# A change to a kernel

A Trainium2 kernel in raw Bass. Each change is traced through the code before it is run; then its result is given, and at the end why.

## The inputs

From the reference program:

~~~python
kernel_name = 'mk_decoder_postln_d1_seqx_r4_b5c017'
~~~

The reference program's inputs, by name, type and shape:

~~~text
x: float32 [16, 256, 512]
ctx_512: float32 [16, 256, 128]
L0_attn_Wq: float32 [512, 512]
L0_attn_bq: float32 [512]
L0_attn_Wk: float32 [512, 512]
L0_attn_bk: float32 [512]
L0_attn_Wv: float32 [512, 512]
L0_attn_bv: float32 [512]
L0_attn_Wo: float32 [512, 512]
L0_attn_bo: float32 [512]
L0_ffn_w_gate: float32 [2048, 512]
L0_ffn_w_up: float32 [2048, 512]
L0_ffn_w_down: float32 [512, 2048]
~~~

## The kernel

This version passes the check below. Parts that the changes do not touch are left out, as marked.

~~~python
from contextlib import ExitStack
import concourse.bass as bass
from concourse import mybir
ALU = mybir.AluOpType
ACT = mybir.ActivationFunctionType
F32 = mybir.dt.float32
BF16 = mybir.dt.bfloat16
FP8 = mybir.dt.float8e4
AX_X = mybir.AxisListType.X
P = 128
EPS = 1e-5
MAGIC = 1.5 * 2.0 ** 23
class Signal:
    def __init__(self, sem, per_batch, unit=1, credit=0):
        self.sem, self.per_batch, self.unit, self.credit = sem, per_batch, unit, credit
    def value(self, n, k):
        return n * (self.per_batch * self.unit) + (k + self.credit) * self.unit
def after(eng, signal, n, k=None):
    v = signal.value(n, signal.per_batch if k is None else k)
    if v > 0:
        eng.wait_ge(signal.sem, v)
def decoder_layer(nc, x, ctx, wq, bq, wk, bk, wv, bv, wo, bo, w_gate, w_up, w_down, hadamard, identity, out):
    B, L, D = x.shape
    T, DK = ctx.shape[1:]
    F = w_gate.shape[0]
    DC, FC = D // P, F // P
    LT, TT = L // P, T // P
    HD = 16
    NH, NG = D // HD, DK // HD
    GQ = NH // NG
    LIN_SCALE = float(32) ** -0.5
    SLOT = 1024
# ... lines 33 to 42 stand in the diff
            return stack.enter_context(nc.sbuf_tensor(name, shape, dt))
        def sem(name):
            return stack.enter_context(nc.semaphore(name))
        def signal(name, per_batch, unit=1, credit=0):
            return Signal(sem(name), per_batch, unit, credit)
        psum = stack.enter_context(nc.psum_tensor("psum", [P, 4, SLOT], F32))
        ident = sb("ident", [P, P])
        ident16 = sb("ident16", [P, P], BF16)
        had = sb("had", [P, P])
        magic = sb("magic", [P, 1])
# ... lines 53 to 59 stand in the diff
        gateT = sb("gateT", [P, DC, F], FP8)
        upT = sb("upT", [P, DC, F], FP8)
        downT = sb("downT", [P, FC, D], FP8)
        absum = sb("absum", [P, 16])
        abtot = sb("abtot", [P, 3])
        wscale = sb("wscale", [P, 3])
        wthr = sb("wthr", [P, 3])
        wnthr = sb("wnthr", [P, 3])
        x_in = sb("x_in", [P, LT, D])
        y1 = sb("y1", [P, 2, LT, D])
        c_in = sb("c_in", [P, TT, DK])
        work = sb("work", [P, 4, DC * L])
        xT, phiq = (work[:, i, :].rearrange("p (c l) -> p c l", c=DC) for i in (0, 3))
        elu, kv = (work[:, i, :].rearrange("p (t d) -> p t d", t=LT) for i in (1, 2))
        qp = [work[:, 1, 0:512].bitcast(BF16).rearrange("p (c l) -> p c l", c=DC),
              work[:, 1, 512:1024].bitcast(BF16).rearrange("p (c l) -> p c l", c=DC),
              work[:, 3, 0:512].bitcast(BF16).rearrange("p (c l) -> p c l", c=DC)]
# ... lines 77 to 89 stand in the diff
        attn_mem = sb("attn_mem", [P, 8192])
        qst = attn_mem[:, 0:4096].bitcast(BF16).rearrange("p (h l) -> p h l", h=NH)
        prob = attn_mem[:, 4096:8192].rearrange("p (g t s) -> p g t s", g=2, t=TT)
        mneg = sb("mneg", [P, 2, LT, NH // 2])
        mp = sb("mp", [NH // 2, 2, 2, L], BF16)
        rden = sb("rden", [P, LT, NH // 2])
        r2 = sb("r2", [P, LT, D])
        y2 = sb("y2", [P, LT, D])
        gstats = sb("gstats", [P, LT, 6])
        gmv = sb("gmv", [P, LT, 2])
        gvare = sb("gvare", [P, LT])
        grstd = sb("grstd", [P, LT])
        fstats = sb("fstats", [P, LT, 6])
        fmv = sb("fmv", [P, LT, 2])
# ... lines 104 to 121 left out
        r3 = sb("r3", [P, LT, D])
        ones = r3[:, 0, 0:P]
        q_dram = nc.dram_tensor("q_dram", (2, 3, D, L), BF16, kind="Internal").ap()
# ... lines 125 to 127 left out
        orders = {
            "sp": """c_store.0-3 t_load.2-2 t_load.0-1 x_fetch x_split-1 x_stack.0-1 c_store.1-3 x_stack.1-1 s_mT.0-1 t_load.1-1
                s_mT.1-1""",
            "pe": """s_pv.7-3/1 x_load-1/0 s_out.1-3/2 t_sum.2-3/1 x_split-2/3 t_quarter.1.3-3/2 t_quarter.2.0-3/2 x_k.0-1/1
                t_quarter.2.1-3/0 t_quarter.2.2-3/2 t_quarter.2.3-3/0 t_sum.0-2/0 x_k.1-1 x_kst.0-2/3 d_hT-3/0 d_hx-3/2
                x_v.0-1/0 x_v.1-1 d_qx-3/1 s_max.0-2/2 s_max.1-2/3 t_quarter.0.0-2/1 s_max.2-2/0 c_gate.0-3/1 s_max.3-2/2
# ... lines 134 to 165 left out
        def unit_of(name, args):
# ... lines 167 to 174 left out
            return {"x_load": "xT", "x_c": "S", "x_split": "y1T", "d_hT": "hT", "d_hx": "hx", "d_qx": "qxT"}.get(name)
        steps_of, slot_of, fills = {}, {}, []
        for engine, text in orders.items():
# ... lines 178 to 196 left out
        reader = {}
        owner = {}
        def region(u):
            return psum[:, place[u][0], :]
        def fill_begins(pe, u, n):
            slot = place[u][0]
            if slot in owner:
                batch, v = owner[slot]
                after(pe, reader[v][0], batch, reader[v][1])
            owner[slot] = (n, u)
        def fill_ends(mm, u):
            mm.then_inc(filled[chain[u], place[u][0]].sem, 1)
        def unit_filled(eng, u, n):
            slot, k = place[u]
            after(eng, filled[chain[u], slot], n, k + 1)
        consts_in = sem("consts_in")
        consts_set = sem("consts_set")
        bias_step = sem("bias_step")
        bias_set = sem("bias_set")
        raw_in = [sem(f"raw_in{m}") for m in range(4)]
        ff_in = [signal(f"ff_in{m}", 1, 16) for m in range(3)]
        sums_step = signal("sums_step", 6)
        scale_made = signal("scale_made", 6)
        lower_made = [signal(f"lower_made{k}", 6) for k in range(2)]
        tern_made = signal("tern_made", 12)
        square_filled = sem("square_filled")
        square_read = {"act": sem("square_read_act"), "dve": sem("square_read_dve")}
        wscale_made = signal("wscale_made", 3)
        weights_made = signal("weights_made", 12)
# ... lines 226 to 233 stand in the diff
        kv_made = signal("kv_made", 1)
        phiq_made = signal("phiq_made", 1)
# ... lines 236 to 241 stand in the diff
        q2_made = signal("q2_made", 1)
        q_out = [signal(f"q{i}_out", 1, 16) for i in range(3)]
        q_stacked = [signal(f"q_stacked{h}", 6, 16) for h in range(2)]
        neg_max = signal("neg_max", 16)
        m0_made = [signal(f"m0_made{h}", 1) for h in range(2)]
        m1_made = [signal(f"m1_made{h}", 1) for h in range(2)]
        m_stacked = [signal(f"m_stacked{h}", 2, 16) for h in range(2)]
        exp_made = signal("exp_made", 2 * NG)
        OT_made = signal("OT_made", NG)
        norm_step = [signal(f"norm_step{h}", 2) for h in range(2)]
        r2_made = signal("r2_made", 2)
        ln2 = signal("ln2", 5)
        rstd2 = signal("rstd2", 1)
# ... lines 255 to 263 left out
        d_made = signal("d_made", 4)
        fly = [signal(f"fly{t}", 8) for t in range(LT)]
        dT_made = signal("dT_made", 4)
        hd_made = signal("hd_made", 4)
        dscale = signal("dscale", 10)
        hd_round = signal("hd_round", 4)
        qd_made = signal("qd_made", 4)
        qdT_made = signal("qdT_made", 2)
        ln3 = signal("ln3", 8)
        rstd3 = signal("rstd3", 2)
        y3_made = signal("y3_made", 2)
        stored = [signal(f"stored{t}", 1, 16) for t in range(LT)]
        reader.update({"xT": (xT_made, 1), "K": (phik_made, 1), "V": (kv_made, 1), "Q": (phiq_made, 1),
# ... lines 277 to 283 stand in the diff
        reader.update({f"scores{u}": (exp_made, u + 1) for u in range(2 * NG)})
        reader.update({f"pv{g}": (OT_made, g + 1) for g in range(NG)})
        reader.update({f"gate{j}": (sil_made, j + 1) for j in range(4)})
        reader.update({f"up{j}": (d_made, j + 1) for j in range(4)})
        reader.update({f"dT{t}{'ab'[k]}": (dT_made, 2 * t + k + 1) for t in range(LT) for k in range(2)})
        reader.update({f"H{t}{'ab'[k]}": (hd_made, 2 * t + k + 1) for t in range(LT) for k in range(2)})
        reader.update({f"q{t}": (qdT_made, t + 1) for t in range(LT)})
        reader.update({f"dn{t}": (ln3, 4 * t + 1) for t in range(LT)})
        block = stack.enter_context(nc.Block())
        def all_batches(engine, w):
            steps = w.steps()
            for i in range(-LEAD, B + LEAD):
                for off, name, args in steps_of[engine]:
# ... lines 297 to 300 left out
        def _(sp):
            for m, w in enumerate((wq, wk, wv, wo)):
                sp.dma_start(raw_sq[m], w.rearrange("(t p) d -> p t d", p=P)).then_inc(raw_in[m], 16)
                if m == 0:
                    sp.dma_start(ident[:, :], identity).then_inc(consts_in, 16)
                    sp.dma_start(had[:, :], hadamard).then_inc(consts_in, 16)
                    for j, b in enumerate((bk, bv, bq, bo)):
                        sp.dma_start(braw[3 * j:3 * j + 3], b.rearrange("(o d) -> o d", o=1).broadcast_to([3, D]))\
# ... lines 309 to 317 left out
            class Sync:
# ... lines 319 to 326 left out
                def x_fetch(self, n):
# ... lines 328 to 330 left out
                    after(sp, k_parts, n - 1)
                    after(sp, v_made, n - 1)
                    load_context(n)
                def x_stack(self, n, h):
                    after(sp, exp_made, n - 1, 8 * (h + 1))
                    for part, blocks in enumerate(((0, 3, 5), (1, 4), (2,))):
                        after(sp, q_out[part], n)
                        for b in blocks:
                            sp.dma_start(qst[b * HD:(b + 1) * HD, 16 * h:16 * h + 16, :],
                                         q_dram[n % 2, part, 256 * h:256 * h + 256].rearrange("(h d) l -> d h l", d=HD))\
                                .then_inc(q_stacked[h].sem, 16)
                def x_split(self, n):
                    after(sp, q_stacked[0], n - 2)
                    after(sp, q_stacked[1], n - 2)
# ... lines 345 to 348 left out
                def s_mT(self, n, h):
                    after(sp, m0_made[h], n)
                    sp.dma_start(qst[KR:KR + 1, 16 * h:16 * h + 16, :], mp[:, h, 0, :]).then_inc(m_stacked[h].sem, 16)
                    after(sp, m1_made[h], n)
                    sp.dma_start(qst[KR + 1:KR + 2, 16 * h:16 * h + 16, :], mp[:, h, 1, :])\
                        .then_inc(m_stacked[h].sem, 16)
                def c_store(self, n, t):
                    after(sp, y3_made, n, t + 1)
                    sp.dma_start(out[n].rearrange("(t p) d -> p t d", p=P)[:, t, :], r3[:, t, :])\
                        .then_inc(stored[t].sem, 16)
            all_batches("sp", Sync())
            for t in range(LT):
                after(sp, stored[t], B - 1)
# ... lines 362 to 367 stand in the diff
                m, k = divmod(i, 2)
                if i >= 4:
                    pe.wait_ge(square_read[("act", "dve")[i % 2]], i // 2 - 1)
                pe.wait_ge(raw_in[m], 16)
                for dc in range(DC):
                    for e in range(2):
                        last = tr(psum[:, i % 4, (2 * dc + e) * P:(2 * dc + e + 1) * P],
                                  raw_sq[m][:, 2 * k + e, dc * P:(dc + 1) * P], ident[:, :])
                last.then_inc(square_filled, 1)
            for who in ("act", "dve"):
                pe.wait_ge(square_read[who], 4)
            class Tensor:
                def steps(self):
# ... lines 381 to 387 left out
                def t_sum(self, n, m):
# ... lines 389 to 391 left out
                    fill_ends(mm(region(u)[:, 0:1], ones, abtot[:, m:m + 1], start=True, stop=True), u)
                def t_quarter(self, n, m, k):
                    u = f"quarter{m}{k}"
                    fill_begins(pe, u, n)
                    pe.wait_ge(tern_made.sem, 4 * m + k + 1)
                    o = region(u).bitcast(BF16).rearrange("p (a b t) -> p a b t", a=4, b=4)
                    src = tern[k % 2].rearrange("p (b a t) -> p a b t", a=4, b=4)
                    for a in range(4):
                        for b in range(4):
                            last = tr(o[:, a, b, :], src[:, a, b, :], ident16[:, :])
                    fill_ends(last, u)
                def x_kst(self, n, h):
                    u = f"kst{h}"
                    fill_begins(pe, u, n)
                    after(pe, k_parts, n)
# ... lines 407 to 413 stand in the diff
                    after(pe, x_loaded, n)
                    o = region("xT").rearrange("p (c l) -> p c l", c=DC)
                    for c in range(DC):
                        for t in range(LT):
                            last = tr(o[:, c, t * P:(t + 1) * P], x_in[:, t, c * P:(c + 1) * P], ident[:, :])
                    fill_ends(last, "xT")
                def key_or_value(self, n, u, w, j, t):
# ... lines 421 to 427 stand in the diff
                        fill_ends(last, u)
                def x_k(self, n, t):
                    if t == 0:
                        after(pe, xT_made, n)
                        pe.wait_ge(bias_set, BIASES)
                    self.key_or_value(n, "K", "k", 0, t)
                def x_v(self, n, t):
                    if t == 0:
                        after(pe, xT_made, n)
                        pe.wait_ge(bias_set, BIASES)
                    self.key_or_value(n, "V", "v", 1, t)
                def x_q(self, n, e):
                    if e == 0:
                        after(pe, xT_made, n)
# ... lines 442 to 448 stand in the diff
                        fill_ends(last, "Q")
                def x_c(self, n):
                    fill_begins(pe, "S", n)
                    after(pe, kv_made, n)
                    for c in range(DC):
                        o = region("S")[:, c * L:(c + 1) * L]
                        mm(o, kv[:, 0, c * P:(c + 1) * P], upper[:, :], start=True, stop=False, skip_group_check=True)
                        last = mm(o[:, P:L], kv[:, 1, c * P:(c + 1) * P], upper[:, 0:P], start=False, stop=True,
                                  skip_group_check=True)
                    fill_ends(last, "S")
                def x_o(self, n, t):
                    if t == 0:
# ... lines 461 to 467 stand in the diff
                        fill_ends(last, "O")
                def x_split(self, n):
                    fill_begins(pe, "y1T", n)
                    after(pe, ln1, n)
                    o = region("y1T").rearrange("p (c l) -> p c l", c=DC)
                    for c in range(DC):
                        for t in range(LT):
# ... lines 475 to 488 stand in the diff
                    fill_begins(pe, u, n)
                    after(pe, neg_max, n, 8 * (h + 1))
                    for t in range(LT):
                        last = tr(region(u)[0:NH // 2, t * P:(t + 1) * P], mneg[:, h, t, :], ident[:, :])
                    fill_ends(last, u)
                def s_pv(self, n, g):
                    u = f"pv{g}"
                    fill_begins(pe, u, n)
                    if g == 0:
                        after(pe, v_made, n)
                    after(pe, exp_made, n, 2 * g + 2)
                    for t in range(TT):
                        for h in range(GQ):
                            last = mm(region(u)[32 * h:32 * h + 32, 0:L], vpad[:, t, g, :],
                                      prob[:, g % 2, t, h * L:(h + 1) * L], start=t == 0, stop=t == TT - 1,
                                      skip_group_check=True)
# ... lines 505 to 510 stand in the diff
                    fill_begins(pe, v, n)
                    for h in range(0, GQ, 2):
                        last = mm(region(v)[:, h * L:(h + 2) * L], kst[0:KM, g, t * P:(t + 1) * P],
                                  qst[0:KM, GQ * g + h:GQ * g + h + 2, :], start=True, stop=True)
                    fill_ends(last, v)
                def s_out(self, n, h):
                    u = f"out{h}"
                    fill_begins(pe, u, n)
                    after(pe, OT_made, n, 4 * (h + 1))
# ... lines 520 to 526 stand in the diff
                    after(pe, had4, n)
                    o = region("hT").rearrange("p (c l) -> p c l", c=DC)
                    for c in range(DC):
                        for t in range(LT):
                            last = tr(o[:, c, t * P:(t + 1) * P], hb2[:, t, c, :], ident[:, :])
                    fill_ends(last, "hT")
                def d_hx(self, n):
                    fill_begins(pe, "hx", n)
                    after(pe, hT_made, n)
                    for t in range(LT):
                        for c in range(DC):
                            last = mm(region("hx")[:, t * D + c * P:t * D + (c + 1) * P], hT[:, c, t * P:(t + 1) * P],
                                      had[:, :], start=True, stop=True)
                    fill_ends(last, "hx")
                def d_qx(self, n):
# ... lines 542 to 544 left out
                    for c in range(DC):
                        for t in range(LT):
                            last = tr(o[:, c, t * P:(t + 1) * P], qx[:, t, c * P:(c + 1) * P], ident16[:, :])
                    fill_ends(last, "qxT")
                def gate_or_up(self, n, u, w, j):
                    t, half = divmod(j, 2)
                    fill_begins(pe, u, n)
                    for k in range(2):
                        f0 = half * HALF + k * 512
                        for c in range(DC):
                            last = mm(region(u)[:, k * 512:(k + 1) * 512], qxT[:, c, t * P:(t + 1) * P],
# ... lines 556 to 565 left out
                def c_dT(self, n, t, k):
# ... lines 567 to 569 left out
                    for c in range(8):
                        last = tr(region(u)[:, c * P:(c + 1) * P], act_d[:, t, 8 * k + c, :], ident[:, :])
                    fill_ends(last, u)
                def c_H(self, n, t, k):
# ... lines 574 to 576 left out
                    for c in range(8):
                        last = mm(region(u)[:, c * P:(c + 1) * P], dT[:, 8 * k + c, :], had[:, :],
                                  start=True, stop=True)
                    fill_ends(last, u)
                def c_q(self, n, t):
                    u = f"q{t}"
                    fill_begins(pe, u, n)
                    for c in range(FC):
                        if c % 8 == 0:
                            after(pe, qd_made, n, 2 * t + c // 8 + 1)
                        last = tr(region(u).bitcast(BF16)[:, c * P:(c + 1) * P], qd[:, c * P:(c + 1) * P], ident16[:, :])
                    fill_ends(last, u)
                def c_dn(self, n, t):
# ... lines 590 to 592 left out
                    for c in range(FC):
                        last = mm(region(u)[:, 0:D], qdT[:, c, :], downT[:, c, :], start=c == 0, stop=c == FC - 1)
# ... lines 595 to 604 left out
        def square_copies(eng, who, copy):
            for i in range(("act", "dve").index(who), 8, 2):
                m, k = divmod(i, 2)
                eng.wait_ge(square_filled, i + 1)
                copy(wT["qkvo"[m]][:, :, 2 * k * P:(2 * k + 2) * P],
                     psum[:, i % 4, :].rearrange("p (c e) -> p c e", c=DC)).then_inc(square_read[who], 1)
        @block.scalar
        def _(act):
            def copy(dst, src):
                return nc.scalar.activation(dst, src, ACT.Copy)
# ... lines 615 to 617 left out
            act.wait_ge(consts_set, CONSTS)
            square_copies(act, "act", copy)
            class Scalar:
                def steps(self):
                    return {"t_quarter": self.t_quarter, "x_kst": self.x_kst, "x_load": self.x_load,
                            "x_k": self.x_k, "x_q": self.x_q, "x_split": self.x_split, "x_q1": self.x_q1,
                            "s_mT": self.s_mT, "s_scores": self.s_scores, "d_hT": self.d_hT, "d_hx": self.d_hx,
                            "d_round": self.d_round, "d_qx": self.d_qx, "c_gate": self.c_gate, "c_dT": self.c_dT,
                            "c_H": self.c_H, "c_round": self.c_round, "c_q": self.c_q}
                def t_quarter(self, n, m, k):
                    unit_filled(act, f"quarter{m}{k}", n)
                    src = region(f"quarter{m}{k}").bitcast(BF16).rearrange("p (a f) -> p a f", a=4)
                    dst = downT[:, 4 * k:4 * k + 4, :] if m == 2 else (gateT, upT)[m][:, :, 512 * k:512 * (k + 1)]
                    nc.scalar.activation(dst, src, ACT.Copy, saturate=False).then_inc(weights_made.sem, 1)
                def x_kst(self, n, h):
                    u = f"kst{h}"
                    after(act, exp_made, n - 1, 8 * (h + 1))
                    unit_filled(act, u, n)
# ... lines 636 to 641 stand in the diff
                def x_k(self, n, t):
                    after(act, q_out[0], n - 1)
                    after(act, q_out[1], n - 1)
                    after(act, q2_made, n - 1)
                    unit_filled(act, "K", n)
                    exp(work[:, 1, :], region("K"), bias=neg_one[:, 0:1]).then_inc(elu_made.sem, 1)
                def x_q(self, n, e):
                    after(act, phik_made, n)
                    unit_filled(act, "Q", n)
# ... lines 651 to 656 stand in the diff
                    copy(qp[1], qres).then_inc(q1_made.sem, 1)
                def s_mT(self, n, h):
                    unit_filled(act, f"mT{h}", n)
                    copy(mp[:, h, 0, :], region(f"mT{h}")[0:NH // 2, 0:L]).then_inc(m0_made[h].sem, 1)
                def s_scores(self, n, u):
                    g, t = divmod(u, TT)
                    if t == 0 and g >= 2:
                        unit_filled(act, f"pv{g - 2}", n)
                    unit_filled(act, f"scores{u}", n)
                    exp(prob[:, g % 2, t, :], region(f"scores{u}"), scale=1.0 / HD ** 0.5).then_inc(exp_made.sem, 1)
                def d_hT(self, n):
                    unit_filled(act, "hT", n)
                    copy(hT, region("hT").rearrange("p (c l) -> p c l", c=DC)).then_inc(hT_made.sem, 1)
                def d_hx(self, n):
                    unit_filled(act, "hx", n)
                    copy(hx, region("hx").rearrange("p (l d) -> p l d", l=LT)).then_inc(hx_made.sem, 1)
                def d_round(self, n):
                    after(act, xscale, n, 4)
                    for t in range(LT):
                        nc.scalar.activation(hx[:, t, :], hx[:, t, :], ACT.Identity, bias=magic[:, 0:1],
                                             scale=sc[:, 3, t:t + 1]).then_inc(hx_round.sem, 1)
                def d_qx(self, n):
                    unit_filled(act, "qxT", n)
                    copy(qxT, region("qxT").bitcast(BF16)[:, 0:1024].rearrange("p (c l) -> p c l", c=DC))\
                        .then_inc(qxT_made.sem, 1)
                def c_gate(self, n, j):
# ... lines 683 to 686 left out
                    unit_filled(act, f"gate{j}", n)
                    nc.scalar.activation(sil[:, j % 2, :], region(f"gate{j}"), ACT.Silu,
                                         scale=sc[:, 4, j // 2:j // 2 + 1]).then_inc(sil_made.sem, 1)
                def c_dT(self, n, t, k):
                    u = f"dT{t}{'ab'[k]}"
                    after(act, d_made, n)
                    unit_filled(act, u, n)
                    copy(dT[:, 8 * k:8 * k + 8, :], region(u).rearrange("p (c t) -> p c t", c=8))\
                        .then_inc(dT_made.sem, 1)
                def c_H(self, n, t, k):
# ... lines 697 to 699 left out
                    unit_filled(act, u, n)
                    copy(act_e[:, 8 * k:8 * k + 8, :], region(u).rearrange("p (c t) -> p c t", c=8))\
                        .then_inc(hd_made.sem, 1)
                def c_round(self, n, t):
                    after(act, dscale, n, 5 * t + 4)
                    for k in range(2):
                        e = act_e[:, 8 * k:8 * k + 8, :].rearrange("p c t -> p (c t)")
                        nc.scalar.activation(e, e, ACT.Identity, bias=magic[:, 0:1],
                                             scale=ds[:, 3, t:t + 1]).then_inc(hd_round.sem, 1)
                def c_q(self, n, t):
                    u = f"q{t}"
                    unit_filled(act, u, n)
                    copy(qdT[:, :, :].rearrange("p c t -> p (c t)"), region(u).bitcast(BF16)).then_inc(qdT_made.sem, 1)
            all_batches("act", Scalar())
        @block.vector
        def _(dve):
            nc.vector.memset(magic[:, :], MAGIC).then_inc(consts_set, 1)
# ... lines 717 to 727 stand in the diff
            nc.vector.tensor_tensor_scan(upper[:, 0:P], ident[:, :], ident[:, :], 0.0, ALU.add, ALU.bypass)\
                .then_inc(bias_set, 1)
            nc.vector.tensor_reduce(bmask[:, 0, :], ident[0:12, 0:12].rearrange("p (m k) -> p m k", m=NB), AX_X, ALU.add)\
                .then_inc(bias_step, 1)
            nc.vector.tensor_reduce(bmask[:, 1, 0:3], ident[0:12, 0:12].rearrange("p (m k) -> p k m", m=NB), AX_X, ALU.add)\
                .then_inc(bias_step, 1)
            dve.wait_ge(bias_step, 4)
            for m in range(NB):
                nc.vector.tensor_scalar(bsel[0:12, m, :], bsel[0:12, m, :], bmask[:, 0, m:m + 1], None, ALU.add)\
                    .then_inc(bias_set, 1)
            nc.vector.tensor_scalar(braw, braw, bmask[:, 0, 0:1], bmask[:, 0, 2:3], ALU.add, ALU.add)\
                .then_inc(bias_step, 1)
            dve.wait_ge(bias_step, 5)
            nc.vector.tensor_copy(bpart[0], braw).then_inc(bias_step, 1)
# ... lines 742 to 747 left out
            nc.vector.tensor_scalar(brow[0:12, :], bpart[0], bmask[:, 1, 0:1], None, ALU.mult).then_inc(bias_step, 1)
            dve.wait_ge(bias_step, 10)
            nc.vector.scalar_tensor_tensor(out=brow[0:12, :], in0=bpart[1], scalar=bmask[:, 1, 1:2], in1=brow[0:12, :],
                                           op0=ALU.mult, op1=ALU.add).then_inc(bias_step, 1)
            dve.wait_ge(bias_step, 11)
            nc.vector.scalar_tensor_tensor(out=brow[0:12, :], in0=bpart[2], scalar=bmask[:, 1, 2:3], in1=brow[0:12, :],
                                           op0=ALU.mult, op1=ALU.add).then_inc(bias_set, 1)
            square_copies(dve, "dve", nc.vector.tensor_copy)
            def statistics(n, signal_, first, r, st, m_v, ve, tiles):
# ... lines 757 to 766 left out
                nc.vector.tensor_scalar(ve[:, a:b], m_v[:, a:b, 1], EPS, None, ALU.add).then_inc(signal_.sem, 1)
            class Vector:
# ... lines 769 to 776 left out
                def t_abs(self, n, m):
                    dve.wait_ge(ff_in[m].sem, 16)
                    nc.vector.tensor_reduce(absum[:, :], ffn_mem[:, :].rearrange("p (a b) -> p a b", a=16), AX_X,
                                            ALU.add, apply_absolute_value=True).then_inc(sums_step.sem, 1)
                    dve.wait_ge(sums_step.sem, 2 * m + 1)
                    nc.vector.tensor_reduce(abtot[:, m:m + 1], absum[:, :], AX_X, ALU.add).then_inc(sums_step.sem, 1)
                def t_sum(self, n, m):
                    unit_filled(dve, f"sum{m}", n)
                    nc.vector.tensor_scalar(wscale[:, m:m + 1], region(f"sum{m}")[:, 0:1], 1.0 / (F * D), EPS,
# ... lines 786 to 797 left out
                def t_quarter(self, n, m, k):
                    i = 4 * m + k
                    dve.wait_ge(lower_made[k % 2].sem, i // 2 + 1)
                    if i >= 2:
                        m_, k_ = divmod(i - 2, 4)
                        unit_filled(dve, f"quarter{m_}{k_}", n)
# ... lines 804 to 810 left out
                def x_v(self, n, t):
                    unit_filled(dve, "V", n)
# ... lines 813 to 820 left out
                def x_ctx(self, n):
                    unit_filled(dve, "S", n)
                    after(dve, phiq_made, n)
                    nc.vector.scalar_tensor_tensor(out=work[:, 3, :], in0=work[:, 3, :], scalar=LIN_SCALE,
                                                   in1=region("S"), op0=ALU.mult, op1=ALU.mult)\
                        .then_inc(ctx_made.sem, 1)
                def x_o(self, n, t):
                    unit_filled(dve, "O", n)
                    after(dve, q0_made, n - 2)
                    nc.vector.tensor_tensor(y1[:, n % 2].rearrange("p l d -> p (l d)"), region("O"),
                                            x_in[:, :, :].rearrange("p l d -> p (l d)"), ALU.add).then_inc(ln1.sem, 1)
                    after(dve, ln1, n, 1)
                    statistics(n, ln1, 1, y1[:, n % 2], stats, mv, vare, (0, 1))
                def x_norm(self, n):
                    after(dve, rstd1, n)
                    for t in range(LT):
# ... lines 837 to 842 stand in the diff
                                            ALU.subtract).then_inc(qres_made.sem, 1)
                def x_q2(self, n):
                    after(dve, q1_made, n)
                    nc.vector.tensor_tensor(qp[2], qres, qp[1], ALU.subtract).then_inc(q2_made.sem, 1)
                def s_max(self, n, u):
                    h, t, g = u // 8, u // 4 % 2, u % 4
                    unit_filled(dve, f"max{u}", n)
                    nc.vector.tensor_reduce(mneg[:, h, t, GQ * g:GQ * (g + 1)],
                                            region(f"max{u}").rearrange("p (h t) -> p h t", h=GQ), AX_X, ALU.max,
                                            negate=True).then_inc(neg_max.sem, 1)
                def s_mT(self, n, h):
                    after(dve, m0_made[h], n)
                    nc.vector.tensor_tensor(mp[:, h, 1, :], region(f"mT{h}")[0:NH // 2, 0:L], mp[:, h, 0, :],
# ... lines 856 to 873 stand in the diff
                    statistics(n, ln2, 0, r2, fstats, fmv, fvare, (0, 1))
                def d_norm(self, n):
                    after(dve, rstd2, n)
                    for t in range(LT):
                        nc.vector.tensor_scalar(y2[:, t, :], r2[:, t, :], fmv[:, t, 0:1], frstd[:, t:t + 1],
                                                ALU.subtract, ALU.mult).then_inc(y2_made.sem, 1)
                def scales(self, n, sig, k, s, src, size, dequant):
                    root = float(size) ** -0.5
                    nc.vector.tensor_reduce(s[0], src, AX_X, ALU.max, apply_absolute_value=True).then_inc(sig.sem, 1)
                    after(dve, sig, n, k + 1)
                    nc.vector.tensor_scalar(s[1], s[0], root, EPS, ALU.mult, ALU.max).then_inc(sig.sem, 1)
                    after(dve, sig, n, k + 2)
                    nc.vector.reciprocal(s[2], s[1]).then_inc(sig.sem, 1)
# ... lines 887 to 891 left out
                def d_had(self, n):
# ... lines 893 to 896 left out
                    for j, op in enumerate((ALU.add, ALU.subtract)):
# ... lines 898 to 901 left out
                    for j, op in enumerate((ALU.add, ALU.subtract)):
                        nc.vector.tensor_tensor(b[:, :, j, :], a[:, :, 0, :], a[:, :, 1, :], op).then_inc(had4.sem, 1)
                def d_hx(self, n):
                    after(dve, hx_made, n)
                    self.scales(n, xscale, 0, [sc[:, j, :] for j in range(6)], hx, D, (0, 1))
                def c_up(self, n, j):
                    t, half = divmod(j, 2)
                    unit_filled(dve, f"up{j}", n)
# ... lines 910 to 917 left out
                def c_fly(self, n, t, s):
# ... lines 919 to 925 left out
                    for j, op in enumerate((ALU.add, ALU.subtract)):
# ... lines 927 to 940 left out
                def c_dn(self, n, t):
                    unit_filled(dve, f"dn{t}", n)
                    after(dve, stored[t], n - 1)
                    nc.vector.scalar_tensor_tensor(out=r3[:, t, :], in0=region(f"dn{t}")[:, 0:D], scalar=ds[:, 4, t:t + 1],
                                                   in1=y2[:, t, :], op0=ALU.mult, op1=ALU.add).then_inc(ln3.sem, 1)
# ... lines 946 to 953 left out
        def _(pool):
            def copy(dst, src):
                return nc.gpsimd.tensor_scalar(dst, src, 1.0, None, ALU.mult)
            def inverse_root(dst, src, sig):
                nc.gpsimd.tensor_tensor(dst, src, neg_half[:, 0:dst.shape[1]], ALU.pow).then_inc(sig.sem, 1)
            pool.wait_ge(consts_set, CONSTS)
            pool.wait_ge(consts_in, 16 * 6)
            class Pool:
# ... lines 962 to 972 left out
                def x_prep(self, n):
                    after(pool, c_loaded, n)
                    after(pool, kst_made[0], n - 1)
                    after(pool, kst_made[1], n - 1)
                    c = c_in[:, :, :].rearrange("p t (g o d) -> p (t g) o d", o=1, d=HD)
                    k = kst_in[:, :, :, :].rearrange("p t g r -> p (t g) r")
                    copy(k[:, :, 0:48].rearrange("p m (b d) -> p m b d", b=3),
                         c.broadcast_to([P, TT * NG, 3, HD])).then_inc(k_parts.sem, 1)
                    after(pool, k_parts, n, 1)
                    nc.gpsimd.tensor_tensor(kres[:, :, :], c[:, :, 0, :], k[:, :, 0:16], ALU.subtract)\
                        .then_inc(k_parts.sem, 1)
                    after(pool, k_parts, n, 2)
                    copy(k[:, :, 48:80].rearrange("p m (b d) -> p m b d", b=2),
                         kres[:, :, :].rearrange("p m (o d) -> p m o d", o=1)
                         .broadcast_to([P, TT * NG, 2, HD])).then_inc(k_parts.sem, 1)
# ... lines 988 to 993 stand in the diff
                    copy(vpad[:, :, :, 0:HD].rearrange("p t g d -> p (t g) d"),
                         c_in[:, :, :].rearrange("p t (g d) -> p (t g) d", d=HD)).then_inc(v_made.sem, 1)
                def x_o(self, n, t):
                    after(pool, ln1, n, 6)
                    inverse_root(rstd[:, :], vare[:, :], rstd1)
                def d_ln(self, n):
                    after(pool, ln2, n, 5)
                    inverse_root(frstd[:, :], fvare[:, :], rstd2)
                def c_dn(self, n, t):
                    after(pool, ln3, n, 4 * t + 4)
                    inverse_root(grstd[:, t:t + 1], gvare[:, t:t + 1], rstd3)
            all_batches("pool", Pool())
_INS = ["x", "ctx_512", "L0_attn_Wq", "L0_attn_bq", "L0_attn_Wk", "L0_attn_bk", "L0_attn_Wv", "L0_attn_bv",
# ... lines 1007 to 1027 left out
~~~

## The check

Each version is built for the chip and then run in the instruction-level simulator with its race detector on. The run must end, and the outputs must be finite and agree with the reference within bounds. A version can fail by a data race, a semaphore race, a deadlock, NaN or inf, wrong values, a read of memory that it has not written, or a refusal by the build. The simulator fills memory that was never written with NaN and refuses most reads of bytes that still belong to an earlier tile. The race detector takes semaphore waits and drains, with what follows from them, as order. Queue order serves between TensorE's matmuls and transposes, except in the row-tile case below; on another engine it does not order a compute instruction's write after an earlier compute instruction's read, whatever the distance. It also counts as data races, when nothing orders them, two engines on one PSUM bank and 32-partition quadrant, reads included; two matmuls from different row tiles of one tiling mode into one bank and quadrant; and two Pool instructions in which different Q7 cores both read or both write the same 16 partitions, the cores being counted from each operand's start partition. A wait on an engine's compute instruction covers its earlier compute instructions. Most reads of SBUF or PSUM bytes last written under another tensor's name are refused, padding included.

## Change 1, to the kernel above

~~~diff
--- before.py
+++ after.py
@@ -33,10 +33,11 @@
     KR = 6 * HD
     KM = KR + 2
     HALF = F // 2
-    CONSTS = 8
+    CONSTS = 10
     LEAD = 4
     BIASES = 7
     NB = 4
+    NOT = 5
     assert (L, T, D, F, DK) == (256, 256, 512, 2048, 128)
     with ExitStack() as stack:
         def sb(name, shape, dt=F32):
@@ -53,7 +54,7 @@
         neg_half = sb("neg_half", [P, LT])
         wT = {m: sb(f"wT_{m}", [P, DC, D]) for m in "qkvo"}
         brow = sb("brow", [P, D], BF16)
-        bsel = sb("bsel", [P, NB, L], BF16)
+        bsel = sb("bsel", [P, NB, 1], BF16)
         upper = sb("upper", [P, L])
         neg_one = sb("neg_one", [P, 1])
         bmask = sb("bmask", [12, 2, NB])
@@ -77,13 +78,15 @@
         qres = work[:, 2, :].rearrange("p (c l) -> p c l", c=DC)
         braw, bres = (work[0:12, 0, D * i:D * (i + 1)] for i in range(2))
         bpart = [work[0:12, 1, 256 * i:256 * (i + 1)].bitcast(BF16) for i in range(3)]
-        OT = sb("OT", [P, NG, L])
-        att = sb("att", [P, LT, D // 2])
+        OT = sb("OT", [P, NOT, L])
+        yT = sb("yT", [P, DC, L])
+        k2 = sb("k2", [P, 2, 2, T])
+        even = sb("even", [P, 2])
         stats = sb("stats", [P, LT, 6])
         mv = sb("mv", [P, LT, 2])
         vare = sb("vare", [P, LT])
         rstd = sb("rstd", [P, LT])
-        kst_in = sb("kst_in", [P, TT, NG, 100], BF16)
+        kst_in = sb("kst_in", [P, TT, NG, 132], BF16)
         kres = sb("kres", [P, TT * NG, HD])
         vpad = sb("vpad", [P, TT, NG, 32])
         kst = sb("kst", [P, NG, T], BF16)
@@ -226,8 +229,8 @@
         x_loaded = signal("x_loaded", 1, 16)
         c_loaded = signal("c_loaded", 1, 16)
         v_made = signal("v_made", 1)
-        k_parts = signal("k_parts", 4)
-        kst_made = [signal(f"kst_made{h}", 1) for h in range(2)]
+        k_parts = signal("k_parts", 5)
+        kst_made = [signal(f"kst_made{h}", 3) for h in range(2)]
         xT_made = signal("xT_made", 1)
         elu_made = signal("elu_made", 2)
         phik_made = signal("phik_made", 1)
@@ -236,6 +239,7 @@
         ctx_made = signal("ctx_made", 1)
         ln1 = signal("ln1", 8)
         rstd1 = signal("rstd1", 1)
+        yT_made = signal("yT_made", 1)
         q0_made = signal("q0_made", 1)
         qres_made = signal("qres_made", 1)
         q1_made = signal("q1_made", 1)
@@ -277,7 +281,7 @@
                        "S": (ctx_made, 1), "O": (ln1, 1), "y1T": (qres_made, 1),
                        "hT": (hT_made, 1), "hx": (hx_made, 1), "qxT": (qxT_made, 1)})
         for h in range(2):
-            reader.update({f"kst{h}": (kst_made[h], 1), f"mT{h}": (m1_made[h], 1), f"out{h}": (norm_step[h], 2)})
+            reader.update({f"kst{h}": (kst_made[h], 3), f"mT{h}": (m1_made[h], 1), f"out{h}": (norm_step[h], 2)})
         reader.update({f"sum{m}": (wscale_made, m + 1) for m in range(3)})
         reader.update({f"quarter{m}{k}": (weights_made, 4 * m + k + 1) for m in range(3) for k in range(4)})
         reader.update({f"max{u}": (neg_max, u + 1) for u in range(16)})
@@ -362,6 +366,8 @@
         @block.tensor
         def _(pe):
             mm, tr = nc.tensor.matmul, nc.tensor.transpose
+            def bias_rows(j, width):
+                return bsel[:, j, :].broadcast_to([P, width])
             pe.wait_ge(consts_in, 16 * 6)
             pe.wait_ge(consts_set, CONSTS)
             for i in range(8):
@@ -407,7 +413,15 @@
                     o = region(u).bitcast(BF16)[:, 0:1024].rearrange("p (g t) -> p g t", g=4)
                     for g in range(4):
                         for t in range(TT):
-                            last = tr(o[0:KM, g, t * P:(t + 1) * P], kst_in[:, t, 4 * h + g, 0:KM], ident16[:, :])
+                            tr(o[0:KM, g, t * P:(t + 1) * P], kst_in[:, t, 4 * h + g, 0:KM], ident16[:, :])
+                    o = region(u)[:, 512:1024].rearrange("p (c t) -> p c t", c=2)
+                    for c in range(2):
+                        for t in range(TT):
+                            for k in (0, 48, 100):
+                                for i in range(4):
+                                    last = mm(o[32 * i:32 * i + 32, c, t * P:(t + 1) * P],
+                                              kst_in[:, t, 4 * h + 2 * c + i // 2, k:k + 32], ident16[:, :],
+                                              start=k == 0, stop=k == 100, skip_group_check=True)
                     fill_ends(last, u)
                 def x_load(self, n):
                     fill_begins(pe, "xT", n)
@@ -421,7 +435,7 @@
                     if t == 0:
                         fill_begins(pe, u, n)
                     o = region(u)[:, t * D:(t + 1) * D]
-                    mm(o, bsel[:, j, 0:P], brow[:, :], start=True, stop=False)
+                    mm(o, bias_rows(j, P), brow[:, :], start=True, stop=False)
                     for c in range(DC):
                         last = mm(o, xT[:, c, t * P:(t + 1) * P], wT[w][:, c, :], start=False, stop=c == DC - 1)
                     if t == LT - 1:
@@ -442,7 +456,7 @@
                         pe.wait_ge(bias_set, BIASES)
                         fill_begins(pe, "Q", n)
                     o = region("Q")[:, e * L:(e + 1) * L]
-                    mm(o, brow[:, e * P:(e + 1) * P], bsel[:, 2, :], start=True, stop=False)
+                    mm(o, brow[:, e * P:(e + 1) * P], bias_rows(2, L), start=True, stop=False)
                     for c in range(DC):
                         last = mm(o, wT["q"][:, c, e * P:(e + 1) * P], xT[:, c, :], start=False, stop=c == DC - 1)
                     if e == DC - 1:
@@ -461,7 +475,7 @@
                         fill_begins(pe, "O", n)
                         after(pe, ctx_made, n)
                     o = region("O")[:, t * D:(t + 1) * D]
-                    mm(o, bsel[:, 3, 0:P], brow[:, :], start=True, stop=False)
+                    mm(o, bias_rows(3, P), brow[:, :], start=True, stop=False)
                     for c in range(DC):
                         last = mm(o, phiq[:, c, t * P:(t + 1) * P], wT["o"][:, c, :], start=False, stop=c == DC - 1)
                     if t == LT - 1:
@@ -475,14 +489,16 @@
                             last = tr(o[:, c, t * P:(t + 1) * P], y1[:, n % 2, t, c * P:(c + 1) * P], ident[:, :])
                     fill_ends(last, "y1T")
                 def s_max(self, n, u):
-                    h, t, g = u // 8, u // 4 % 2, 4 * (u // 8) + u % 4
+                    h, t, g = u // 8, u // 4 % 2, u % 4
                     if u % 8 == 0:
-                        after(pe, q_stacked[h], n)
+                        after(pe, yT_made, n)
                         after(pe, kst_made[h], n)
                     fill_begins(pe, f"max{u}", n)
-                    for i in range(GQ):
-                        last = mm(region(f"max{u}")[:, i * T:(i + 1) * T], qst[0:KR, GQ * g + i, t * P:(t + 1) * P],
-                                  kst[0:KR, g, :], start=True, stop=True)
+                    for i in range(2):
+                        r = 2 * (g % 2) + i
+                        last = mm(region(f"max{u}")[:, i * 512:(i + 1) * 512],
+                                  yT[32 * r:32 * r + 32, 2 * h + g // 2, t * P:(t + 1) * P],
+                                  k2[32 * r:32 * r + 32, g // 2, :, :], start=True, stop=True)
                     fill_ends(last, f"max{u}")
                 def s_mT(self, n, h):
                     u = f"mT{h}"
@@ -505,6 +521,7 @@
                     fill_ends(last, u)
                 def s_scores(self, n, u):
                     if u % 8 == 0:
+                        after(pe, q_stacked[u // 8], n)
                         after(pe, m_stacked[u // 8], n)
                     g, t = divmod(u, TT)
                     v = f"scores{u}"
@@ -520,7 +537,7 @@
                     for t in range(LT):
                         for g in range(4):
                             last = tr(region(u)[:, t * D + g * P:t * D + (g + 1) * P],
-                                      OT[:, 4 * h + g, t * P:(t + 1) * P], ident[:, :])
+                                      OT[:, (4 * h + g) % NOT, t * P:(t + 1) * P], ident[:, :])
                     fill_ends(last, u)
                 def d_hT(self, n):
                     fill_begins(pe, "hT", n)
@@ -636,6 +653,10 @@
                     copy(kst[0:KM, 4 * h:4 * h + 4, :],
                          region(u).bitcast(BF16)[0:KM, 0:1024].rearrange("p (g t) -> p g t", g=4))\
                         .then_inc(kst_made[h].sem, 1)
+                    after(act, neg_max, n - 1 + h, 16 - 8 * h)
+                    for e in range(2):
+                        nc.scalar.activation(k2[:, :, e, :], region(u)[:, 512:1024].rearrange("p (c t) -> p c t", c=2),
+                                             ACT.Copy, scale=even[:, e:e + 1]).then_inc(kst_made[h].sem, 1)
                 def x_load(self, n):
                     unit_filled(act, "xT", n)
                     copy(work[:, 0, :], region("xT")).then_inc(xT_made.sem, 1)
@@ -651,6 +672,8 @@
                     exp(work[:, 1, :], region("Q"), bias=neg_one[:, 0:1]).then_inc(elu_made.sem, 1)
                 def x_split(self, n):
                     unit_filled(act, "y1T", n)
+                    after(act, neg_max, n - 1)
+                    copy(yT[:, :, :], region("y1T").rearrange("p (c l) -> p c l", c=DC)).then_inc(yT_made.sem, 1)
                     copy(qp[0], region("y1T").rearrange("p (c l) -> p c l", c=DC)).then_inc(q0_made.sem, 1)
                 def x_q1(self, n):
                     after(act, qres_made, n)
@@ -717,11 +740,13 @@
             nc.vector.memset(ones, 1.0).then_inc(consts_set, 1)
             nc.vector.memset(neg_half[:, :], -0.5).then_inc(consts_set, 1)
             nc.vector.memset(neg_one[:, :], -1.0).then_inc(consts_set, 1)
-            nc.vector.memset(kst_in[:, :, :, KR:], 1.0).then_inc(consts_set, 1)
+            nc.vector.memset(kst_in[:, :, :, KR:100], 1.0).then_inc(consts_set, 1)
             nc.vector.memset(vpad[:, :, :, HD:HD + 1], 1.0).then_inc(consts_set, 1)
             nc.vector.memset(vpad[:, :, :, HD + 1:], 0.0).then_inc(consts_set, 1)
             dve.wait_ge(consts_in, 16 * 6)
             nc.vector.tensor_copy(ident16[:, :], ident[:, :]).then_inc(consts_set, 1)
+            nc.vector.tensor_reduce(even[:, :], ident[:, :].rearrange("p (r e d) -> p e r d", r=4, e=2),
+                                    mybir.AxisListType.XY, ALU.add).then_inc(consts_set, 2)
             nc.vector.memset(brow[:, :], 0.0).then_inc(bias_step, 1)
             nc.vector.memset(bsel[:, :, :], 0.0).then_inc(bias_step, 1)
             nc.vector.memset(upper[:, P:L], 1.0).then_inc(bias_set, 1)
@@ -837,6 +862,7 @@
                         nc.vector.tensor_scalar(y1[:, n % 2, t, :], y1[:, n % 2, t, :], mv[:, t, 0:1], rstd[:, t:t + 1],
                                                 ALU.subtract, ALU.mult).then_inc(ln1.sem, 1)
                 def x_split(self, n):
+                    after(dve, yT_made, n)
                     after(dve, q0_made, n)
                     after(dve, ln1, n)
                     nc.vector.tensor_tensor(qres, region("y1T").rearrange("p (c l) -> p c l", c=DC), qp[0],
@@ -856,18 +882,21 @@
                                             ALU.subtract).then_inc(m1_made[h].sem, 1)
                 def s_pv(self, n, g):
                     unit_filled(dve, f"pv{g}", n)
-                    nc.vector.tensor_copy(OT[:, g, :], region(f"pv{g}")[:, 0:L]).then_inc(OT_made.sem, 1)
+                    if g >= NOT:
+                        unit_filled(dve, "out0", n)
+                    nc.vector.tensor_copy(OT[:, g % NOT, :], region(f"pv{g}")[:, 0:L]).then_inc(OT_made.sem, 1)
                 def s_out(self, n, h):
                     u = f"out{h}"
                     unit_filled(dve, u, n)
                     o = region(u).rearrange("p (t h c) -> p t h c", t=LT, h=NH // 2)
                     nc.vector.reciprocal(rden[:, :, :], o[:, :, :, HD]).then_inc(norm_step[h].sem, 1)
                     after(dve, norm_step[h], n, 1)
-                    nc.vector.tensor_tensor(att[:, :, :].rearrange("p t (h d) -> p t h d", h=NH // 2), o[:, :, :, 0:HD],
+                    att = r2[:, :, 256 * h:256 * h + 256]
+                    nc.vector.tensor_tensor(att.rearrange("p t (h d) -> p t h d", h=NH // 2), o[:, :, :, 0:HD],
                                             rden[:, :, :].rearrange("p t (h o) -> p t h o", o=1)
                                             .broadcast_to([P, LT, NH // 2, HD]), ALU.mult).then_inc(norm_step[h].sem, 1)
                     after(dve, norm_step[h], n, 2)
-                    nc.vector.tensor_tensor(r2[:, :, 256 * h:256 * h + 256], att[:, :, :],
+                    nc.vector.tensor_tensor(att, att,
                                             y1[:, n % 2, :, 256 * h:256 * h + 256], ALU.add).then_inc(r2_made.sem, 1)
                 def d_ln(self, n):
                     after(dve, r2_made, n)
@@ -988,6 +1017,10 @@
                     after(pool, k_parts, n, 3)
                     nc.gpsimd.tensor_tensor(k[:, :, 80:96], kres[:, :, :], k[:, :, 48:64], ALU.subtract)\
                         .then_inc(k_parts.sem, 1)
+                    after(pool, k_parts, n, 4)
+                    copy(k[:, :, 100:132].rearrange("p m (b d) -> p m b d", b=2),
+                         k[:, :, 80:96].rearrange("p m (o d) -> p m o d", o=1)
+                         .broadcast_to([P, TT * NG, 2, HD])).then_inc(k_parts.sem, 1)
                 def s_copy(self, n):
                     after(pool, c_loaded, n)
                     after(pool, OT_made, n - 1)
~~~

### Trace

1. The hunks, in order.
- Constants: `CONSTS` 8 to 10, new `NOT = 5`.
- `bsel` [P,4,256] to [P,4,1] bf16.
- `OT` goes from 8 to 5 slices and `att` goes away. `yT`, `k2` and `even` are new. `kst_in` rows go from 100 to 132.
- `k_parts` 4 to 5, `kst_made` 1 to 3, new `yT_made`, and the reader of `kst{h}` becomes (kst_made, 3).
- PE: `bias_rows` broadcast; 48 matmuls in the second bank of `kst{h}`; `s_max` on `yT`/`k2` in 32-row tiles; the `q_stacked` wait moves to `s_scores`; `s_out` indexes modulo 5.
- ACT: two masked copies into `k2`; a copy into `yT`.
- DVE: memset bounds, the `even` reduce, a `yT_made` wait, the `OT` ring with an `out0` wait, and `r2` used as scratch.
- Pool: a fifth step, a copy into columns 100:132.

2. Constants. The increments are magic, ones, neg_half, neg_one, kst_in, two vpad memsets and ident16, so 8, plus `.then_inc(consts_set, 2)` = 10. All printed waits ask for 10. `even` reads `ident` after `consts_in` 96. With p = 32r+16e+d, even[p,e] is 1 exactly when p//16 % 2 == e. The shapes are [P,2,4,16] to [P,2]. This closes.

3. Space per partition. bsel −2040, OT 8192 to 5120 (−3072), att −4096, yT +4096, k2 +4096, even +8, kst_in +1024. The net is +16 bytes. The total cannot be formed, and growth is small.

4. Bias operand. `bsel[:, j, :].broadcast_to([P, width])` has step 0 and count 128 or 256. All columns of a selector were equal before, because the setup adds one per-partition scalar over a zeroed row. Offsets are 0, 2, 4 and 6 bytes, and the Trainium skill's SBUF page asks only for element-size alignment. A repeated source has no write hazard. `bias_set` still counts its four selector writes. Values are unchanged.

5. Pool. `k_parts`: copy (1), subtract (2), copy (3), subtract (4), wait 4, copy (5). The last copies columns 80:96 into [P,16,2,16] at 100:132, and the wait orders the read of 80:96. The memset `KR:100` covers 96..99, and PE reads 0:98, 48:80 and 100:132, so every byte is written. Refill waits on both `kst_made` n−1 at 3, after the PE reads.

6. The `kst` fill. Transposes take bf16 0:1024, the first 2 KiB bank; matmuls take fp32 512:1024, the second. For (c,t)=(0,0), k=0 and i=0..3 each start one quadrant, then k=48 and k=100 accumulate. At (0,1) k=0 clears bits of the bank × quadrant again; does that lose (0,0)? Its group has ended and only bits are cleared, as the PSUM page says, so data stays. The last, (1,1), is the same. Rows 0:32 hold hi,hi; 48:80 mid,mid; 100:132 lo,lo. Each output quadrant therefore holds K twice, for group 4h+2c+i//2. All these matmuls use 128 rows, so no row-tile conflict arises.

7. Masked copies. `region(u)[:, 512:1024]` as [P,2,256] times a [P,1] scale goes to `k2[:, :, e, :]`. ScalarE may read PSUM and take a pointer scale. The slot is released only at 3, after both. Can h=1 overwrite k2 too early? The wait is neg_max value(n, 8), so all eight h=0 units have been reduced and their matmuls are done. h=0 waits for value(n−1, 16), which is 0 for n=0 and skipped. Closed.

8. `s_max` by hand. u=0: h=0,g=0; i=0 uses rows 0:32, i=1 rows 32:64, chunk 0. Even/odd masks give heads 0,1 and 2,3 at columns 0, 256, 512, 768, which is DVE's `(h t)` split. u=5: g=1,t=1; rows 64:96 and 96:128, chunk 0. u=15: h=1,g=3,t=1; chunk 3, k2 slice 1, rows 64:128. This matches group 7, heads 28..31. Each matmul has N=512 fp32, one bank. The two row tiles write different banks. A later unit in the slot waits on the reader through `fill_begins`, so different row tiles never meet unordered.

9. `yT`. ACT waits neg_max n−1 full (16), then writes all 1024 columns; PE waits `yT_made`. The release of `y1T` is `qres_made`, which follows `q0_made`, which follows both ACT reads, so no ACT/DVE bank conflict appears.

10. The moved `q_stacked` wait. Readers of `qst` are now only `s_scores`: u=0 waits h=0, u=8 waits h=1. `x_stack` n waits exp_made n−1 at 8(h+1), which still implies the previous q_stacked wait was met, so the increments of two batches do not mix. SP lists `x_stack` before `s_mT` for each h, so rows 96 and 97 are safe.

11. `OT` ring. Writes g=0..7 go to 0,1,2,3,4,0,1,2; `s_out.1` reads 4,0,1,2. g=5 overwrites slot 0 after `unit_filled(dve, "out0", n)`, which covers PE's transposes. Does g=0 of batch n+1 overrun `s_out.1` of n? The PE list begins `s_pv.7-3`, then `s_out.1-3`. `s_pv.0` must precede `s_pv.7`, so for batch n+1 it sits at offset 2, later in the pass. The `pv0` filled wait then covers `s_out.1`. Closed.

12. `r2` as scratch. Does the product write pass `d_norm` n−1, a DVE read? DVE queue order is not enough, but `after(dve, norm_step[h], n, 1)` waits on the later reciprocal, which covers earlier DVE instructions. The in-place add follows norm_step 2 and touches identical elements. The two halves are disjoint.

13. Deadlock. New edges include ACT `x_kst.1` on neg_max 8 of the same batch, ACT `x_split` on neg_max n−1, DVE pv5 on out0. Printed PE entries put `x_kst.0-2` before `s_max.0-2`..`s_max.3-2`, with no `x_kst.1` among them, so the fill of kst1 comes later. `x_split-2` is near the start of a pass, after the previous pass's `s_max.15`, which must precede `s_pv.7-3`. Holding kst1's slot would block if s_max.4..7 reused it. ACT and DVE orders, and the places of `x_kst.1` and `s_out.0`, are left out, so this stays an open risk without a printed cycle.

14. Weighing. Counts, layouts, ownership and reuse all close. The riskiest new access is the single `k2` rewritten for h=1, closed by `after(act, neg_max, n - 1 + h, 16 - 8 * h)`. The main remaining hazard is a cycle with the unseen orders. The forecast is a pass, with deadlock as the likeliest alternative.

Verdict before the run: it passes the check (chance of passing: 70 in 100).

### Result

The version passed the check.

## Why change 1 passed

A near version failed with a data race:

~~~text
PsumBankConflict: PSUM bank conflict (core 0): PE WRITE(psum) and the earlier PE WRITE(psum) both use PSUM bank 4, partitions 0-31, and nothing orders them: the earlier instruction is PE instruction #224 and engine PE is only synchronized with PE instructions through #213. PSUM collision: two Tensor Engine matmuls from different row tiles (stationary operands at SBUF partitions 0 and 32, tiling mode 32x128) write the same PSUM bank quadrant (partitions 0-127 and 0-127) without ordering. The PE array runs different row tiles of one tiling mode concurrently; on trn2 this is NRT error 1004 (PSUM_COLLISION) at 4 or more fp32 columns per matmul and silently wrong sums at 1-2 columns.
[cut]
~~~

From that version to this one:

~~~diff
--- before.py
+++ after.py
@@ -490,13 +490,14 @@
                     fill_ends(last, "y1T")
                 def s_max(self, n, u):
-                    h, t, c, e = u // 8, u // 4 % 2, u // 2 % 2, u % 2
+                    h, t, g = u // 8, u // 4 % 2, u % 4
                     if u % 8 == 0:
                         after(pe, yT_made, n)
                         after(pe, kst_made[h], n)
                     fill_begins(pe, f"max{u}", n)
-                    for i in range(4):
-                        rows = slice(32 * i, 32 * i + 32)
-                        last = mm(region(f"max{u}")[:, i * T:(i + 1) * T], yT[rows, 2 * h + c, t * P:(t + 1) * P],
-                                  k2[rows, c, e, :], start=True, stop=True, skip_group_check=True)
+                    for i in range(2):
+                        r = 2 * (g % 2) + i
+                        last = mm(region(f"max{u}")[:, i * 512:(i + 1) * 512],
+                                  yT[32 * r:32 * r + 32, 2 * h + g // 2, t * P:(t + 1) * P],
+                                  k2[32 * r:32 * r + 32, g // 2, :, :], start=True, stop=True)
                     fill_ends(last, f"max{u}")
                 def s_mT(self, n, h):
@@ -871,7 +872,7 @@
                     nc.vector.tensor_tensor(qp[2], qres, qp[1], ALU.subtract).then_inc(q2_made.sem, 1)
                 def s_max(self, n, u):
-                    h, t, c, e = u // 8, u // 4 % 2, u // 2 % 2, u % 2
+                    h, t, g = u // 8, u // 4 % 2, u % 4
                     unit_filled(dve, f"max{u}", n)
-                    nc.vector.tensor_reduce(mneg[:, h, t, 8 * c + e:8 * c + 8:2],
+                    nc.vector.tensor_reduce(mneg[:, h, t, GQ * g:GQ * (g + 1)],
                                             region(f"max{u}").rearrange("p (h t) -> p h t", h=GQ), AX_X, ALU.max,
                                             negate=True).then_inc(neg_max.sem, 1)
~~~

The riskiest access is the `s_max` product, now built from 32-row tiles of `yT` and `k2`. The rule comes from the message and the PSUM skill page: different row tiles of one tiling mode must not write one bank and quadrant without ordering, and TensorE queue order does not order them.

The near version ran `for i in range(4)` with rows 32*i and wrote `i * T:(i + 1) * T`, 256 fp32 columns each. That put i=0 and i=1 in one 2 KiB bank, and i=2 and i=3 in the next. The message names PE writes to bank 4, with stationary operands at partitions 0 and 32 in mode 32x128. These are likely i=0 and i=1 of one unit, since it does not name the source line.

The passing version has two matmuls. Each writes `i * 512:(i + 1) * 512`, exactly one bank. Even and odd heads, split by the mask, fill the 512 columns through `k2[32 * r:32 * r + 32, g // 2, :, :]`, so one row tile serves two heads. Banks then hold one row tile per unit, and a later unit in the slot passes `after(pe, reader[v][0], batch, reader[v][1])` in `fill_begins`. The new `kst` matmuls contract over all 128 rows, so they have no row tiles to collide. Chip behaviour of the passing version was not run.

The trace in hindsight. The forecast was right. Step 8 decided it: "The two row tiles write different banks", with `fill_begins` covering slot reuse.

Step 3 is false: "att −4096". `att` is [P, 2, 256] fp32, which is 2048 bytes, so "The net is +16 bytes" should be +2064. The build accepted it.

Step 11 placed `s_pv.0` "at offset 2, later in the pass". That entry is left out, but the place follows from printed ones: `s_pv.7-3` opens the PE list, and `s_pv.0` needs the maxima that begin at `s_max.0-2`. Step 13 also rested on left-out ACT and DVE orders. The pass settles its deadlock doubt for the simulator and the checker's ordering of the `OT` ring.

To carry over. When a matmul is split into row tiles of fewer than 128 partitions, map each tile's output columns to PSUM banks and check that no two row tiles of one tiling mode share a bank and quadrant without a wait or an explicit drain between them.
